# A change to a kernel

A Trainium2 kernel in raw Bass. Each change is traced through the code before it is run; then its result is given, and at the end why.

## The inputs

From the reference program:

~~~python
kernel_name = 'mk_conv_preact_d2_conv_nhwc192_42a537'
~~~

The reference program's inputs, by name, type and shape:

~~~text
x: float32 [4, 32, 32, 192]
L0_conv_W_in: float32 [192, 768]
L0_conv_conv_w: float32 [384, 1, 3, 3]
L0_conv_conv_b: float32 [384]
L0_conv_W_x: float32 [384, 44]
L0_conv_W_dt: float32 [12, 384]
L0_conv_b_dt: float32 [384]
L0_conv_A_log: float32 [384, 16]
L0_conv_D_param: float32 [384]
L0_conv_W_out: float32 [384, 192]
L0_conv_gamma: float32 [384]
L0_conv_beta: float32 [384]
L1_conv_W_in: float32 [192, 384]
L1_conv_b_in: float32 [384]
L1_conv_conv_w: float32 [384, 1, 3, 3]
L1_conv_ln_g: float32 [384]
L1_conv_ln_b: float32 [384]
L1_conv_W_out: float32 [384, 192]
L1_conv_b_out: float32 [192]
~~~

## The kernel

This version passes the check below. Parts that the changes do not touch are left out, as marked.

~~~python
from contextlib import ExitStack
import concourse.bass as bass
from concourse import mybir
F32 = mybir.dt.float32
I32 = mybir.dt.int32
ALU = mybir.AluOpType
ACT = mybir.ActivationFunctionType
AX = mybir.AxisListType
NB, HH, WW, DM = 4, 32, 32, 192
DI, NS, RK = 384, 16, 12
PX = HH * WW
NPOS = NB * PX
P = 128
CT = DI // P
MP, MT = 96, DM // 96
NX = 512
HP, WP = HH + 2, WW + 2
XD = RK + 2 * NS
GN_EPS, LN_EPS = 1e-5, 1e-5
DECAY, GAIN = 0.6, 0.4
TC = 32
NDIR = 4
SEG = NDIR * NB
# ... lines 24 to 28 left out
CHUNK_GROUP = 4
SQRT, EXP_AND_LN, SILU = 3, 6, 18
# ... lines 31 to 37 left out
def unpack(packed, columns):
    parts, at = {}, 0
    for name, n in columns.items():
        tiles = 1 if name in ("ident", "group_avg") else CT if columns is INNER else MT
        part = packed[:, at:at + n]
# ... lines 43 to 45 left out
def settle(eng, semaphore, count):
    eng.wait_ge(semaphore, 1)
    eng.wait_ge(semaphore, count)
def after(eng, semaphore, count):
    if not isinstance(count, int) or count > 0:
        eng.wait_ge(semaphore, count)
# ... lines 52 to 60 left out
def load_normalise_and_convolve(nc, t, sems, d, x, dst):
    VEC, TEN = (0, 1), 2
    ORDER = (0, TEN, 1)
    TAPS = [(i, j) for i in range(3) for j in range(3)]
    ROWS = HH // 2
    ITEMS, RING = 2 * CT, 3
    with ExitStack() as ctx:
        sem = lambda what: ctx.enter_context(nc.semaphore(f"c_{what}"))
        sb = lambda what, shape: ctx.enter_context(nc.sbuf_tensor(f"c_{what}", shape, F32))
        psum = lambda what, shape: ctx.enter_context(nc.psum_tensor(f"c_{what}", shape, F32))
        pad = [sb(f"pad{c}", [P, HP, WP]) for c in range(CT)]
        diag = sb("diag", [P, len(TAPS), P])
        stats, channel, group_mean = sb("stats", [MP, MT, 2, 6]), sb("channel", [MP, MT, 2]), sb("group_mean", [MP, MT])
# ... lines 74 to 83 stand in the diff
        inner_loaded, model_loaded, w_dt_loaded = sems.params
        cols = lambda half: slice(half * NX, (half + 1) * NX)
        item = lambda b, c, half: ITEMS * b + 2 * ORDER.index(c) + half
        @block.sync
        def _(sp):
            for b in range(NB):
                sp.dma_start(x[:, :, b, :], d["x"].rearrange("(k p) (b n) -> p k b n", p=MP, b=NB)[:, :, b, :]
                             ).then_inc(sems.x_in[b], 16)
        @block.gpsimd
        def _(pool):
            pool.memset(t.gn_eps[:, :], GN_EPS).then_inc(sems.fills, 1)
# ... lines 95 to 104 left out
        def _(pe):
            def group_means(b):
                pe.wait_ge(channel_done, MT * (b + 1))
                after(pe, std_ready, b)
                pe.matmul(group_ps[:, :], t.group_avg, channel[:, :, 0], start=True, stop=True).then_inc(group_mean_ready, 1)
            def group_variances(b):
                pe.wait_ge(group_steps, 4 * b + 4)
                pe.matmul(group_ps[:, :], t.group_avg, spread[:, :], start=True, stop=True).then_inc(group_var_ready, 1)
            def project(b):
                pe.wait_ge(normed, MT * (b + 1))
                for c in ORDER:
                    for half in range(2):
                        place = item(0, c, half) % RING
                        after(pe, ring_read, item(b, c, half) - RING + 1)
                        for k in range(MT):
                            last = pe.matmul(ring[:, place, :], t.w_in0[:, k, c * P:(c + 1) * P], x[:, k, b, cols(half)],
                                             start=(k == 0), stop=(k == MT - 1))
                        last.then_inc(ring_ready, 1)
            def convolve(b, half):
# ... lines 124 to 128 left out
                for k, (i, j) in enumerate(TAPS):
                    last = pe.matmul(conv_ps[:, half, :, :], diag[:, k, :],
# ... lines 131 to 133 left out
            def turn(b, ahead):
                project(b)
                if ahead is not None:
                    group_means(ahead)
                convolve(b, 0)
                if ahead is not None:
                    group_variances(ahead)
                convolve(b, 1)
            pe.wait_ge(model_loaded, 16)
            group_means(0)
            group_variances(0)
            turn(0, 1)
# ... lines 146 to 151 stand in the diff
                if isinstance(b, int) and b:
                    dve.wait_ge(group_steps, 4 * b)
                for k in range(MT):
                    for half in range(2):
                        dve.bn_stats(stats[:, k, half, :], x[:, k, b, cols(half)]).then_inc(stats_done, 1)
# ... lines 157 to 160 left out
            def group_spread(b):
# ... lines 162 to 169 left out
            def group_rstds(b):
# ... lines 171 to 178 left out
            def convolve(b, c, taps):
# ... lines 180 to 191 left out
            def turn(b, ahead):
# ... lines 193 to 216 left out
        def _(act):
            def load_tables(which):
                act.add_instruction(mybir.InstLoadActFuncSet(name=nc.get_next_instruction_name(), act_func_set_id=which))
# ... lines 220 to 230 left out
            def pad_image(b, c):
# ... lines 232 to 252 left out
            def turn(b, ahead):
# ... lines 254 to 268 left out
            act.wait_ge(sems.fills, 1)
            group_stds(0)
            normalise(0)
            for place, c in enumerate(ORDER):
                act.wait_ge(borders, place + 1)
                pad_image(0, c)
            turn(0, 1)
# ... lines 276 to 281 stand in the diff
        sem = lambda what: ctx.enter_context(nc.semaphore(f"ssm_{what}"))
        sb = lambda what, shape, dt=F32: ctx.enter_context(nc.sbuf_tensor(f"ssm_{what}", shape, dt))
        a_neg = sb("a_neg", [P, CT, NS])
# ... lines 285 to 294 left out
        gate = sb("gate", [P, CT, SEG, TC])
# ... lines 296 to 304 left out
        flags = sb("flags", [1, 2], I32)
        ps_y = ctx.enter_context(nc.psum_tensor("ssm_ps_y", [P, CT, SEG, TC], F32))
        ps_bc = ctx.enter_context(nc.psum_tensor("ssm_ps_bc", [P, 2, 2, SEG, TC], F32))
        ps_x = ctx.enter_context(nc.psum_tensor("ssm_ps_x", [P, SEG * TC], F32))
# ... lines 309 to 315 left out
        top_ready, flags_ready, added = sem("top_ready"), sem("flags_ready"), sem("added")
# ... lines 317 to 335 left out
        segs = lambda direction: slice(direction * NB, (direction + 1) * NB)
        before = lambda c, n: c * (NS - 1) + n - 1
        def chunks(eng, work, rest, close):
# ... lines 339 to 356 stand in the diff
            with eng.Fori(1, NS - 1, 2) as n:
                unit(n, 1)
                unit(n + 1, 0)
            unit(NS - 1, 1)
        def weigh_by_u(eng, c, k):
# ... lines 362 to 365 left out
        def _(pool):
# ... lines 367 to 380 left out
            def work(c):
# ... lines 382 to 392 left out
            def rest(c):
                for k in range(CT):
                    pool.wait_ge(scanned[0][k], 2 * c + 2)
                pool.tensor_tensor(spare[:, 1:2], seg_mask[0:1, 0, 0:1], seg_mask[0:1, 0, 0:1], ALU.mult)
                states(pool, lambda n, parity: unit(c, n, 1, before(c, n)))
            chunks(pool, work, rest, lambda c: None)
        @block.scalar
        def _(act):
# ... lines 401 to 414 left out
            def work(c):
# ... lines 416 to 431 left out
            def rest(c):
                for k in range(CT):
                    act.wait_ge(scanned[0][k], 2 * c + 2)
                states(act, lambda n, parity: unit(n, 1, before(c, n)))
# ... lines 436 to 469 left out
            def rest(c):
                spread(1, 1, 1)
                for n in range(1, NS):
                    if n + 1 < NS:
                        spread(n + 1, (n + 1) % 2, 1)
                    add_up(1, before(c, n))
            chunks(pe, work, rest, lambda c: None)
        @block.vector
        def _(dve):
# ... lines 479 to 576 left out
            def rest(c):
                for k in range(CT):
                    settle(dve, summed[0][k], c + 1)
                states(dve, lambda n, parity: unit(n, parity, 1, before(c, n)))
                for k in range(CT):
                    dve.wait_ge(summed[1][k], before(c, NS) + 1)
                    dve.wait_ge(saved[1][k], before(c, NS))
                dve.memset(spare[:, 0:1], 0.0)
            def close(c):
# ... lines 586 to 595 left out
def gate_mix_and_project(nc, t, sems, d, out, y, u):
    VEC, TEN = (0, 1), 2
    TAPS = [(i, j) for i in range(3) for j in range(3)]
    ROWS = HH // 2
    ITEMS = 2 * CT
    MIX_X = (1 + GAIN / 2) / (GAIN / 4 * (1 - DECAY ** 2))
    with ExitStack() as ctx:
        sem = lambda what: ctx.enter_context(nc.semaphore(f"t_{what}"))
        sb = lambda what, shape: ctx.enter_context(nc.sbuf_tensor(f"t_{what}", shape, F32))
        psum = lambda what, shape: ctx.enter_context(nc.psum_tensor(f"t_{what}", shape, F32))
        whole_u = u[:, :, :, :, :].rearrange("p b k h w -> p (b k h w)")
        x = whole_u[0:MP, 0:MT * NPOS].rearrange("p (k b n) -> p k b n", k=MT, b=NB)
        turned = whole_u[:, MT * NPOS:MT * NPOS + CT * PX].rearrange("p (k w h) -> p k w h", k=CT, w=WW)
        factor = whole_u[:, MT * NPOS + CT * PX:].rearrange("p (l i) -> p l i", i=WW)
# ... lines 610 to 616 stand in the diff
        group_mean, spread, group_rstd = sb("group_mean", [MP, MT]), sb("spread", [MP, MT]), sb("group_rstd", [MP, MT])
        shift, spare = sb("shift", [MP, MT]), sb("spare", [1, 64])
        mean_ps, var_ps = psum("mean_ps", [P, NX]), psum("var_ps", [P, NX])
        out_ps = psum("out_ps", [MP, MT, NX])
        ring = psum("ring", [P, 2, NX])
        conv_ps = psum("conv_ps", [P, 2, ROWS, WW])
        group_ps = conv_ps[0:MP, 0, 0, 0:MT]
        borders, diags, factors, shift_product, shift_ready = (
            sem("borders"), sem("diags"), sem("factors"), sem("shift_product"), sem("shift_ready"))
        sum_y_done, mean_ready, centred, squared = sem("sum_y_done"), sem("mean_ready"), sem("centred"), sem("squared")
# ... lines 627 to 629 left out
        xz_ready, ring_ready, ring_read = sem("xz_ready"), sem("ring_ready"), sem("ring_read")
        stats_done, channel_done, group_steps = sem("stats_done"), sem("channel_done"), sem("group_steps")
        group_mean_ready, group_var_ready, group_log, group_rstd_ready = (
            sem("group_mean_ready"), sem("group_var_ready"), sem("group_log"), sem("group_rstd_ready"))
        xn_ready = sem("xn_ready")
        taps_done = [sem(f"taps_done{c}") for c in VEC]
        conv_ready, conv_read, turned_ready = sem("conv_ready"), sem("conv_read"), sem("turned_ready")
        ema_steps = [sem("ema_w_steps"), sem("ema_h_steps")]
        mixed_rows, mixed_columns = sem("mixed_rows"), [sem(f"mixed_columns{k}") for k in range(CT)]
        block = ctx.enter_context(nc.Block())
        avg, eps = t.avg_inner[:, :], t.gn_eps[:, :]
        cols = lambda half: slice(half * NX, (half + 1) * NX)
        rows = lambda half: slice(half * ROWS, (half + 1) * ROWS)
        part = lambda b, half, k=slice(None): y[:, b, k, rows(half), :]
# ... lines 644 to 653 stand in the diff
            return 4 * b + (6 if inner(b, (NB - 2, NB - 1)) else 4 if b == NB - 2 else 2) + half
        carry_waits_dve, carry_waits_act, carry_waits_pool = wait_carriers(nc, t, spare)
        def mix_columns(eng, b, k):
            eng.wait_ge(mixed_rows, b + 1)
            eng.wait_ge(ema_steps[1], (2 * CT + 1) * (b + 1))
            if eng is nc.gpsimd:
                carry_waits_pool()
            eng.tensor_tensor(y[:, b, k, :, :], y[:, b, k, :, :], ema[1][:, k, :, :].rearrange("p w h -> p h w"), ALU.add
                              ).then_inc(mixed_columns[k], 1)
# ... lines 663 to 673 left out
        def _(pool):
            def sums_of_tiles(b, half, n):
                after(pool, mean_ready, n - 1)
                carry_waits_pool()
                here = sum_y[:, half, :]
                pool.tensor_tensor(here, line(b, half, 0), line(b, half, 1), ALU.add).then_inc(sum_y_done, 1)
                pool.wait_ge(sum_y_done, 2 * n + 1)
                carry_waits_pool()
                pool.tensor_tensor(here, here, line(b, half, 2), ALU.add).then_inc(sum_y_done, 1)
            def sums_of_squares(n):
                pool.wait_ge(squared, n + 1)
                after(pool, var_ready, n)
# ... lines 686 to 715 stand in the diff
                act.add_instruction(mybir.InstLoadActFuncSet(name=nc.get_next_instruction_name(), act_func_set_id=which))
            def squares(b, half, n):
                act.wait_ge(centred, n + 1)
                after(act, sum_square_done, 2 * n)
                act.activation(square[:, :, :], lines(b, half), ACT.Square).then_inc(squared, 1)
            def reciprocal_std(n):
                act.wait_ge(var_ready, n + 1)
                after(act, scaled, CT * n)
                act.activation(rstd[:, :], var_ps[:, :], ACT.Ln, bias=eps).then_inc(log_done, 1)
                act.wait_ge(log_done, n + 1)
                act.activation(rstd[:, :], rstd[:, :], ACT.Exp, scale=-0.5).then_inc(rstd_ready, 1)
            def silu_z(i, half):
                for c in range(CT):
                    j = z_item(0, half, c)
                    act.wait_ge(ring_ready, z_item(i, half, c) + 1)
                    after(act, gated, CT * (2 * i + half - 2) + c + 1)
                    act.activation(gate[:, half, c, :], ring[:, j % 2, :], ACT.Silu).then_inc(ring_read, 1)
            def group_rstds(i):
                act.wait_ge(group_var_ready, i + 1)
                act.activation(spread[:, :], group_ps, ACT.Ln, bias=t.gn_eps[0:MP, :]).then_inc(group_log, 1)
                act.wait_ge(group_log, i + 1)
                act.activation(group_rstd[:, :], spread[:, :], ACT.Exp, scale=-0.5).then_inc(group_rstd_ready, 1)
            def pad_image(i):
                for c in range(CT):
                    for half in range(2):
# ... lines 741 to 746 left out
                        act.activation(pad[c][:, 1 + half * ROWS:1 + (half + 1) * ROWS, 1:1 + WW],
                                       ring[:, j % 2, :].rearrange("p (h w) -> p h w", w=WW), ACT.Identity,
                                       bias=t.b_in1[:, c:c + 1]).then_inc(ring_read, 1)
            def finish_conv(i, half):
                act.wait_ge(conv_ready, 2 * i + half + 1)
                after(act, ema_steps[1], (2 * CT + 1) * i - CT - 1)
                act.activation(y[:, i, TEN, rows(half), :], conv_ps[:, half, :, :], ACT.Copy).then_inc(conv_read, 1)
                act.activation(turned[:, TEN, :, rows(half)].rearrange("p w h -> p h w"), conv_ps[:, half, :, :], ACT.Copy
                               ).then_inc(conv_read, 1)
            def exchange(i, c):
                act.wait_ge(taps_done[c], len(TAPS) * (i + 1))
                after(act, ema_steps[1], (2 * CT + 1) * i - CT - 1)
# ... lines 759 to 800 stand in the diff
                pe.wait_ge(sum_y_done, 2 * n + 2)
                after(pe, centred, n)
                pe.matmul(mean_ps[:, :], avg, sum_y[:, half, :], start=True, stop=True).then_inc(mean_ready, 1)
            def variance(n):
                pe.wait_ge(sum_square_done, 2 * n + 2)
# ... lines 806 to 812 stand in the diff
                    for k in range(MT):
                        last = pe.matmul(ring[:, j % 2, :], t.w_in0[:, k, DI + c * P:DI + (c + 1) * P], xz[:, k, cols(half)],
                                         start=(k == 0), stop=(k == MT - 1))
                    last.then_inc(ring_ready, 1)
            def project(b, half, n, w):
                after(pe, out_read, 2 * n)
                for m in range(MT):
                    for k in range(CT):
                        last = pe.matmul(out_ps[:, m, :], w[:, k, m * MP:(m + 1) * MP], part(b, half, k),
                                         start=(k == 0), stop=(k == CT - 1))
                last.then_inc(projected, 1)
            def project_gate(i, half):
                pe.wait_ge(gated, CT * (2 * i + half + 1))
                project(i, half, gate_n(i, half), t.w_out0)
            def project_final(b, half, n):
                pe.wait_ge(scaled, CT * (n + 1))
                project(b, half, n, t.w_out1)
            def group_means(i):
                pe.wait_ge(channel_done, MT * (i + 1))
                after(pe, conv_read, 4 * i)
                pe.matmul(group_ps, t.group_avg, channel[:, :, 0], start=True, stop=True).then_inc(group_mean_ready, 1)
            def group_variances(i):
                pe.wait_ge(group_steps, 4 * i + 4)
                pe.matmul(group_ps, t.group_avg, spread[:, :], start=True, stop=True).then_inc(group_var_ready, 1)
            def project_local(i, c):
# ... lines 838 to 844 stand in the diff
                    last.then_inc(ring_ready, 1)
            def convolve(i, half, taps):
                if taps.start == 0:
                    pe.wait_ge(ring_read, pad_item(i, TEN, 1) + 1)
                    pe.wait_ge(group_log, i + 1)
                    after(pe, conv_read, 4 * i)
                for k in taps:
                    di, dj = TAPS[k]
                    last = pe.matmul(conv_ps[:, half, :, :], diag[:, k, :],
                                     pad[TEN][:, half * ROWS + di:(half + 1) * ROWS + di, dj:dj + WW],
# ... lines 855 to 861 stand in the diff
                z(j, 0, (1, 2))
                z(j, 1, (0, 1))
# ... lines 864 to 926 stand in the diff
            def centre(b, half, n):
                dve.wait_ge(mean_ready, n + 1)
                dve.tensor_tensor(lines(b, half), lines(b, half), mean_ps[:, None, :].broadcast_to([P, CT, NX]), ALU.subtract
# ... lines 930 to 935 left out
            def centre_gate(j, half):
                centre(j, half, gate_n(j, half))
            def centre_final(b, half):
                centre(b, half, final_n(b, half))
            def scale_final(b, half):
                scale(b, half, final_n(b, half), t.gamma1)
            def apply_gate(j, half):
                n = gate_n(j, half)
# ... lines 944 to 950 stand in the diff
                n = gate_n(j, half)
                here = x[:, :, j, cols(half)]
                dve.wait_ge(projected, n + 1)
                dve.tensor_tensor(here, out_ps[:, :, :], here, ALU.add).then_inc(out_read, 2)
                dve.wait_ge(out_read, 2 * n + 2)
                carry_waits_dve()
                for k in range(MT):
                    dve.bn_stats(stats[:, k, half, :], x[:, k, j, cols(half)]).then_inc(stats_done, 1)
# ... lines 959 to 963 left out
            def residual_final(b, half):
                dve.wait_ge(projected, final_n(b, half) + 1)
                for m in range(MT):
                    here = x[:, m, b, cols(half)]
                    dve.scalar_tensor_tensor(here, out_ps[:, m, :], shift[:, m:m + 1], here, ALU.add, ALU.add).then_inc(out_read, 1)
            def group_spread(i):
# ... lines 970 to 974 left out
                dve.tensor_tensor(spread[:, :], spread[:, :], spread[:, :], ALU.mult).then_inc(group_steps, 1)
                dve.wait_ge(group_steps, 4 * i + 3)
# ... lines 977 to 984 stand in the diff
            def convolve(i, c, taps):
                if 0 in taps:
                    dve.wait_ge(ring_read, pad_item(i, c, 1) + 1)
                for k in taps:
                    di, dj = TAPS[k]
                    window, here = pad[c][:, di:di + HH, dj:dj + WW], y[:, i, c, :, :]
                    if k:
                        dve.wait_ge(taps_done[c], len(TAPS) * i + k)
# ... lines 993 to 997 left out
            def ema_forward(b, axis):
# ... lines 999 to 1010 left out
            def ema_backward(b, axis):
                done = (2 * CT + 1) * b + CT
                dve.wait_ge(ema_steps[axis], done)
                last = ema[axis][:, :, :, WW - 1]
                dve.tensor_scalar(last, last, 1 / (1 - DECAY ** 2), None, ALU.mult).then_inc(ema_steps[axis], 1)
                dve.wait_ge(ema_steps[axis], done + 1)
                for k in range(CT):
                    line_back = ema[axis][:, k, :, :].rearrange("p l i -> p (l i)")[:, ::-1]
                    dve.tensor_tensor_scan(line_back, zeros_first, line_back, 0.0, ALU.mult, ALU.add).then_inc(ema_steps[axis], 1)
            def mix_rows(b):
                dve.wait_ge(ema_steps[0], (2 * CT + 1) * (b + 1))
# ... lines 1022 to 1097 stand in the diff
        sem = lambda name: ctx.enter_context(nc.semaphore(name))
        sems = Names()
        sems.x_in = [sem(f"x_in{b}") for b in range(NB)]
        sems.x_again = [sem(f"x_again{b}") for b in range(NB)]
        sems.params = [sem("inner_loaded"), sem("model_loaded"), sem("w_dt_loaded")]
        sems.fills, sems.out_done = sem("fills"), sem("out_done")
        t = Names()
        t.inner_params = sb("inner_params", [P, sum(INNER.values())])
# ... lines 1106 to 1111 stand in the diff
        t.conv_w0, t.conv_w1, t.conv_b0 = inner["conv_w0"], inner["conv_w1"], inner["conv_b0"]
        t.w_x, t.a_log, t.b_dt, t.d_skip = inner["w_x"], inner["a_log"], inner["b_dt"], inner["d_skip"]
        t.w_out0, t.w_out1, t.b_in1, t.ident = inner["w_out0"], inner["w_out1"], inner["b_in1"], inner["ident"]
        t.gamma0, t.beta0, t.gamma1, t.beta1 = inner["gamma0"], inner["beta0"], inner["gamma1"], inner["beta1"]
        t.w_in0, t.w_in1, t.b_out1, t.group_avg = model["w_in0"], model["w_in1"], model["b_out1"], model["group_avg"]
        u = sb("u", [P, NB, CT, HH, WW])
        y = sb("y", [P, NB, CT, HH, WW])
        stages(nc, t, sems, d, out, u, y)
def stages(nc, t, sems, d, out, u, y):
    with nc.sbuf_tensor("xn0", [MP, MT, NB, PX], F32) as xn:
        load_normalise_and_convolve(nc, t, sems, d, xn, u)
# ... lines 1123 to 1140 left out
        return np.ascontiguousarray(np.concatenate(parts, axis=1))
# ... lines 1142 to 1151 left out
~~~

## The check

Each version is built for the chip and then run in the instruction-level simulator with its race detector on. The run must end, and the outputs must be finite and agree with the reference within bounds. A version can fail by a data race, a semaphore race, a deadlock, NaN or inf, wrong values, a read of memory that it has not written, or a refusal by the build. The simulator fills memory that was never written with NaN and refuses most reads of bytes that still belong to an earlier tile.

## Change 1, to the kernel above

~~~diff
--- before.py
+++ after.py
@@ -74,10 +74,12 @@
         spread, std, rstd, offset = (sb(what, [MP, MT]) for what in ("spread", "std", "rstd", "offset"))
         spare = sb("spare", [1, 32])
         ring, conv_ps, group_ps = psum("ring", [P, RING, NX]), psum("conv", [P, 2, ROWS, WW]), psum("group", [MP, MT])
+        z_ps = psum("z", [P, 2, NX])
         borders, diags, stats_done, channel_done = sem("borders"), sem("diags"), sem("stats_done"), sem("channel_done")
         group_mean_ready, group_steps, group_var_ready, std_ready, offset_steps, normed = (
             sem("group_mean_ready"), sem("group_steps"), sem("group_var_ready"), sem("std_ready"), sem("offset_steps"), sem("normed"))
         ring_ready, ring_read, conv_ready, finished = sem("ring_ready"), sem("ring_read"), sem("conv_ready"), sem("finished")
+        z_ready, z_read = sem("z_ready"), sem("z_read")
         taps_done = [sem(f"taps_done{c}") for c in VEC]
         block = ctx.enter_context(nc.Block())
         carry_waits_dve, carry_waits_act, carry_waits_pool = wait_carriers(nc, t, spare)
@@ -146,6 +148,14 @@
             with pe.Fori(1, NB - 1) as b:
                 turn(b, b + 1)
             turn(NB - 1, None)
+            for half in range(2):
+                for c in range(CT):
+                    j = half * CT + c
+                    after(pe, z_read, j - 1)
+                    for k in range(MT):
+                        last = pe.matmul(z_ps[:, j % 2, :], t.w_in0[:, k, DI + c * P:DI + (c + 1) * P], x[:, k, 0, cols(half)],
+                                         start=(k == 0), stop=(k == MT - 1))
+                    last.then_inc(z_ready, 1)
         @block.vector
         def _(dve):
             def channel_statistics(b):
@@ -276,6 +286,11 @@
             with act.Fori(1, NB - 1) as b:
                 turn(b, b + 1)
             turn(NB - 1, None)
+            for half in range(2):
+                for c in range(CT):
+                    j = half * CT + c
+                    act.wait_ge(z_ready, j + 1)
+                    act.activation(t.gate[:, half, c, :], z_ps[:, j % 2, :], ACT.Silu).then_inc(z_read, 1)
             act.wait_ge(w_dt_loaded, 16)
 def selective_scans(nc, t, u, y):
     with ExitStack() as ctx:
@@ -339,18 +354,21 @@
             live = [eng.alloc_register(f"live_any_{eng.engine}"), eng.alloc_register(f"live_rest_{eng.engine}")]
             for reg in live:
                 eng.reg_mov(reg, 1)
-            with eng.Fori(0, HH // CHUNK_GROUP) as group:
+            with eng.Fori(0, 2) as part:
                 with eng.If_ne(live[0], 0):
-                    with eng.Fori(0, CHUNK_GROUP) as i:
-                        c = group * CHUNK_GROUP + i
+                    with eng.Fori(0, HH // CHUNK_GROUP // 2) as group:
                         with eng.If_ne(live[0], 0):
-                            work(c)
-                            with eng.If_ne(live[1], 0):
-                                rest(c)
-                            close(c)
-                            settle(eng, flags_ready, c + 1)
-                            for j, reg in enumerate(live):
-                                eng.reg_load(reg, flags[0:1, j:j + 1])
+                            with eng.Fori(0, CHUNK_GROUP) as i:
+                                c = part * (HH // 2) + group * CHUNK_GROUP + i
+                                with eng.If_ne(live[0], 0):
+                                    work(c)
+                                    with eng.If_ne(live[1], 0):
+                                        rest(c)
+                                    close(c)
+                                    settle(eng, flags_ready, c + 1)
+                                    for j, reg in enumerate(live):
+                                        eng.reg_load(reg, flags[0:1, j:j + 1])
+                                eng.nop()
                         eng.nop()
                 eng.nop()
         def states(eng, unit):
@@ -610,7 +628,7 @@
         xz, xn = sb("xz", [MP, MT, PX]), sb("xn", [MP, MT, PX])
         pad = [sb(f"pad{c}", [P, HP, WP]) for c in range(CT)]
         diag = sb("diag", [P, len(TAPS), P])
-        square, gate = sb("square", [P, CT, NX]), sb("gate", [P, 2, CT, NX])
+        square, gate = sb("square", [P, CT, NX]), t.gate
         sum_y, sum_square, rstd = sb("sum_y", [P, 2, NX]), sb("sum_square", [P, NX]), sb("rstd", [P, NX])
         ema = [sb("ema_w", [P, CT, HH, WW]), sb("ema_h", [P, CT, WW, HH])]
         stats, channel = sb("stats", [MP, MT, 2, 6]), sb("channel", [MP, MT, 2])
@@ -644,10 +662,12 @@
         line = lambda b, half, k: part(b, half, k).rearrange("p h w -> p (h w)")
         lines = lambda b, half: part(b, half).rearrange("p k h w -> p k (h w)")
         inner = lambda image, excepted: not isinstance(image, int) or image not in excepted
+        def turn_item(i):
+            return 2 * ITEMS * i
         def z_item(j, half, c):
-            return (2 * ITEMS * j - ITEMS if inner(j, (0,)) else 0) + half * CT + c
+            return turn_item(j - 1) + (0 if inner(j, (1,)) else ITEMS) + half * CT + c
         def pad_item(i, c, half):
-            return 2 * ITEMS * i + (2 * ITEMS if inner(i, (NB - 1,)) else ITEMS) + 2 * c + half
+            return turn_item(i) + (ITEMS if inner(i, (0, NB - 1)) else 0) + 2 * c + half
         def gate_n(j, half):
             return (4 * j - 4 if inner(j, (0, 1)) else 2 * j) + half
         def final_n(b, half):
@@ -686,30 +706,27 @@
                 pool.tensor_tensor(sum_square[:, :], square[:, 0, :], square[:, 1, :], ALU.add).then_inc(sum_square_done, 1)
                 pool.wait_ge(sum_square_done, 2 * n + 1)
                 pool.tensor_tensor(sum_square[:, :], sum_square[:, :], square[:, 2, :], ALU.add).then_inc(sum_square_done, 1)
-            def turn(b, j):
-                if j is not None:
-                    for half in range(2):
-                        sums_of_tiles(j, half, gate_n(j, half))
-                    for half in range(2):
-                        sums_of_squares(gate_n(j, half))
-                if b is not None:
-                    mix_columns(pool, b, TEN)
-                    for c in range(CT):
-                        pool.wait_ge(mixed_columns[c], b + 1)
-                    for half in range(2):
-                        sums_of_tiles(b, half, final_n(b, half))
-                    for half in range(2):
-                        sums_of_squares(final_n(b, half))
-            turn(None, 0)
+            def norm(image, number):
+                for half in range(2):
+                    sums_of_tiles(image, half, number(image, half))
+                for half in range(2):
+                    sums_of_squares(number(image, half))
+            def norm_of_mixed(b):
+                mix_columns(pool, b, TEN)
+                for c in range(CT):
+                    pool.wait_ge(mixed_columns[c], b + 1)
+                norm(b, final_n)
+            norm(0, gate_n)
+            norm(1, gate_n)
             for c in range(CT):
                 pool.memset(pad[c][:, :, :], 0.0).then_inc(borders, 1)
             for k in range(len(TAPS)):
                 pool.tensor_scalar(diag[:, k, :], t.ident, t.conv_w1[:, TEN, k:k + 1], 1.0, ALU.mult, ALU.mult).then_inc(diags, 1)
-            turn(None, 1)
             with pool.Fori(1, NB - 1) as i:
-                turn(i - 1, i + 1)
-            turn(NB - 2, None)
-            turn(NB - 1, None)
+                norm(i + 1, gate_n)
+                norm_of_mixed(i - 1)
+            norm_of_mixed(NB - 2)
+            norm_of_mixed(NB - 1)
         @block.scalar
         def _(act):
             def load_tables(which):
@@ -759,42 +776,59 @@
                 carry_waits_act()
                 act.activation(turned[:, c, :, :].rearrange("p w h -> p h w"), y[:, i, c, :, :], ACT.Copy
                                ).then_inc(turned_ready, 1)
-            def gate_part(j):
+            def gate_rstds(j):
+                load_tables(EXP_AND_LN)
+                for half in range(2):
+                    reciprocal_std(gate_n(j, half))
+            def first_turn():
+                load_tables(EXP_AND_LN)
+                for half in range(2):
+                    squares(0, half, gate_n(0, half))
+                gate_rstds(0)
+                for half in range(2):
+                    squares(1, half, gate_n(1, half))
+                group_rstds(0)
                 load_tables(SILU)
-                for half in range(2):
-                    squares(j, half, gate_n(j, half))
-                    silu_z(j, half)
-                load_tables(EXP_AND_LN)
-                for half in range(2):
-                    reciprocal_std(gate_n(j, half))
-            def turn(i, b, j):
-                if j is not None:
-                    gate_part(j)
+                act.wait_ge(borders, CT)
+                pad_image(0)
+                for half in range(2):
+                    silu_z(1, half)
+                gate_rstds(1)
+                for half in range(2):
+                    finish_conv(0, half)
+                    exchange(0, half)
+                group_rstds(1)
+            def turn(i):
+                load_tables(SILU)
+                for half in range(2):
+                    squares(i + 1, half, gate_n(i + 1, half))
+                    silu_z(i + 1, half)
+                gate_rstds(i + 1)
                 pad_image(i)
-                if b is not None:
-                    squares(b, 0, final_n(b, 0))
+                squares(i - 1, 0, final_n(i - 1, 0))
                 finish_conv(i, 0)
-                if b is not None:
-                    squares(b, 1, final_n(b, 1))
-                    reciprocal_std(final_n(b, 0))
+                squares(i - 1, 1, final_n(i - 1, 1))
+                reciprocal_std(final_n(i - 1, 0))
                 exchange(i, 0)
                 finish_conv(i, 1)
-                if b is not None:
-                    reciprocal_std(final_n(b, 1))
+                reciprocal_std(final_n(i - 1, 1))
                 exchange(i, 1)
-                if j is not None:
-                    group_rstds(j)
-            gate_part(0)
-            group_rstds(0)
-            act.wait_ge(borders, CT)
-            turn(0, None, 1)
+                group_rstds(i + 1)
+            def last_turn():
+                i = NB - 1
+                pad_image(i)
+                for half in range(2):
+                    finish_conv(i, half)
+                    exchange(i, half)
+                for b in (i - 1, i):
+                    for half in range(2):
+                        squares(b, half, final_n(b, half))
+                    for half in range(2):
+                        reciprocal_std(final_n(b, half))
+            first_turn()
             with act.Fori(1, NB - 1) as i:
-                turn(i, i - 1, i + 1)
-            turn(NB - 1, NB - 2, None)
-            for half in range(2):
-                squares(NB - 1, half, final_n(NB - 1, half))
-            for half in range(2):
-                reciprocal_std(final_n(NB - 1, half))
+                turn(i)
+            last_turn()
         @block.tensor
         def _(pe):
             def mean(n, half):
@@ -806,7 +840,7 @@
                 after(pe, log_done, n)
                 pe.matmul(var_ps[:, :], avg, sum_square[:, :], start=True, stop=True).then_inc(var_ready, 1)
             def z(i, half, tiles):
-                pe.wait_ge(xz_ready, MT * (i + 1))
+                pe.wait_ge(xz_ready, MT * i)
                 for c in tiles:
                     j = z_item(0, half, c)
                     after(pe, ring_read, z_item(i, half, c) - 1)
@@ -838,7 +872,7 @@
                 pe.wait_ge(xn_ready, MT * (i + 1))
                 for half in range(2):
                     j = pad_item(0, c, half)
-                    pe.wait_ge(ring_read, pad_item(i, c, half) - 1)
+                    after(pe, ring_read, pad_item(i, c, half) - 1)
                     for k in range(MT):
                         last = pe.matmul(ring[:, j % 2, :], t.w_in1[:, k, c * P:(c + 1) * P], xn[:, k, cols(half)],
                                          start=(k == 0), stop=(k == MT - 1))
@@ -855,7 +889,37 @@
                                      start=(k == 0), stop=(k == len(TAPS) - 1))
                 if taps.stop == len(TAPS):
                     last.then_inc(conv_ready, 1)
-            def norm_and_z(j):
+            def shift_of_beta():
+                for m in range(MT):
+                    for k in range(CT):
+                        last = pe.matmul(out_ps[:, m, 0:1], t.w_out1[:, k, m * MP:(m + 1) * MP], t.beta1[:, k:k + 1],
+                                         start=(k == 0), stop=(k == CT - 1))
+                last.then_inc(shift_product, 1)
+            def first_turn():
+                shift_of_beta()
+                for half in range(2):
+                    mean(gate_n(0, half), half)
+                for half in range(2):
+                    variance(gate_n(0, half))
+                pe.wait_ge(shift_ready, 1)
+                for half in range(2):
+                    mean(gate_n(1, half), half)
+                    project_gate(0, half)
+                group_means(0)
+                group_variances(0)
+                for c in range(CT):
+                    project_local(0, c)
+                for half in range(2):
+                    z(1, half, range(CT))
+                    variance(gate_n(1, half))
+                pe.wait_ge(diags, len(TAPS))
+                for half in range(2):
+                    project_gate(1, half)
+                    convolve(0, half, range(0, 9))
+                group_means(1)
+                group_variances(1)
+            def turn(i):
+                j, b = i + 1, i - 1
                 mean(gate_n(j, 0), 0)
                 z(j, 0, (0,))
                 mean(gate_n(j, 1), 1)
@@ -864,63 +928,48 @@
                 variance(gate_n(j, 0))
                 z(j, 1, (2,))
                 variance(gate_n(j, 1))
-            def turn(i, b, j):
-                if j is not None:
-                    norm_and_z(j)
                 for c in VEC:
                     project_local(i, c)
-                if j is not None:
-                    project_gate(j, 0)
+                project_gate(j, 0)
                 project_local(i, TEN)
-                if j is not None:
-                    project_gate(j, 1)
+                project_gate(j, 1)
                 convolve(i, 0, range(0, 9))
-                if b is not None:
-                    mean(final_n(b, 0), 0)
+                mean(final_n(b, 0), 0)
                 convolve(i, 1, range(0, 2))
-                if b is not None:
-                    mean(final_n(b, 1), 1)
+                mean(final_n(b, 1), 1)
                 convolve(i, 1, range(2, 5))
-                if b is not None:
-                    variance(final_n(b, 0))
+                variance(final_n(b, 0))
                 convolve(i, 1, range(5, 9))
-                if b is not None:
-                    variance(final_n(b, 1))
-                    project_final(b, 0, final_n(b, 0))
-                if j is not None:
-                    group_means(j)
-                if b is not None:
-                    project_final(b, 1, final_n(b, 1))
-                if j is not None:
-                    group_variances(j)
-            for m in range(MT):
-                for k in range(CT):
-                    last = pe.matmul(out_ps[:, m, 0:1], t.w_out1[:, k, m * MP:(m + 1) * MP], t.beta1[:, k:k + 1],
-                                     start=(k == 0), stop=(k == CT - 1))
-            last.then_inc(shift_product, 1)
-            pe.wait_ge(shift_ready, 1)
-            norm_and_z(0)
-            for half in range(2):
-                project_gate(0, half)
-            group_means(0)
-            group_variances(0)
-            pe.wait_ge(diags, len(TAPS))
-            turn(0, None, 1)
+                variance(final_n(b, 1))
+                project_final(b, 0, final_n(b, 0))
+                group_means(j)
+                project_final(b, 1, final_n(b, 1))
+                group_variances(j)
+            def last_turn():
+                i, b = NB - 1, NB - 2
+                for c in range(CT):
+                    project_local(i, c)
+                for half in range(2):
+                    convolve(i, half, range(0, 9))
+                for half in range(2):
+                    mean(final_n(b, half), half)
+                for half in range(2):
+                    variance(final_n(b, half))
+                for half in range(2):
+                    project_final(b, half, final_n(b, half))
+                    mean(final_n(i, half), half)
+                for half in range(2):
+                    variance(final_n(i, half))
+                for half in range(2):
+                    project_final(i, half, final_n(i, half))
+            first_turn()
             with pe.Fori(1, NB - 1) as i:
-                turn(i, i - 1, i + 1)
-            turn(NB - 1, NB - 2, None)
-            last = NB - 1
-            for half in range(2):
-                mean(final_n(last, half), half)
-            for half in range(2):
-                variance(final_n(last, half))
-            for half in range(2):
-                project_final(last, half, final_n(last, half))
+                turn(i)
+            last_turn()
         @block.vector
         def _(dve):
             def normalise_for_z(b):
-                if inner(b, (0,)):
-                    dve.wait_ge(ring_ready, z_item(b - 1, 1, CT - 1) + 1)
+                after(dve, ring_ready, turn_item(b - 1))
                 for k in range(MT):
                     dve.tensor_scalar(xz[:, k, :], x[:, k, b, :], t.gn_mean[:, k, bass.ds(b, 1)], t.gn_rstd[:, k, bass.ds(b, 1)],
                                       ALU.subtract, ALU.mult).then_inc(xz_ready, 1)
@@ -944,7 +993,8 @@
                 scale(j, half, n, t.gamma0)
                 for k in range(CT):
                     here = line(j, half, k)
-                    dve.wait_ge(ring_read, z_item(j, half, k) + 1)
+                    if inner(j, (0,)):
+                        dve.wait_ge(ring_read, z_item(j, half, k) + 1)
                     dve.wait_ge(scaled, CT * n + k + 1)
                     dve.scalar_tensor_tensor(here, here, t.beta0[:, k:k + 1], gate[:, half, k, :], ALU.add, ALU.mult).then_inc(gated, 1)
             def residual_gate(j, half):
@@ -977,8 +1027,7 @@
                 dve.tensor_tensor(spread[:, :], spread[:, :], channel[:, :, 1], ALU.add).then_inc(group_steps, 1)
             def normalise_for_local(i):
                 dve.wait_ge(group_rstd_ready, i + 1)
-                if inner(i, (0,)):
-                    dve.wait_ge(ring_ready, pad_item(i - 1, CT - 1, 1) + 1)
+                after(dve, ring_ready, turn_item(i))
                 for k in range(MT):
                     dve.tensor_scalar(xn[:, k, :], x[:, k, i, :], group_mean[:, k:k + 1], group_rstd[:, k:k + 1],
                                       ALU.subtract, ALU.mult).then_inc(xn_ready, 1)
@@ -1022,76 +1071,100 @@
                 here = y[:, b, :, :, :].rearrange("p k h w -> p (k h w)")
                 dve.scalar_tensor_tensor(here, here, MIX_X, ema[0][:, :, :, :].rearrange("p k h w -> p (k h w)"), ALU.mult, ALU.add
                                          ).then_inc(mixed_rows, 1)
-            def turn(i, b, j):
-                def gate_step(step, *args):
-                    if j is not None:
-                        step(j, *args)
-                def final_step(step, *args):
-                    if b is not None:
-                        step(b, *args)
-                gate_step(normalise_for_z)
-                gate_step(centre_gate, 0)
+            def first_turn():
+                for half in range(2):
+                    centre_gate(0, half)
+                dve.wait_ge(shift_product, 1)
+                dve.tensor_tensor(shift[:, :], out_ps[:, :, 0], t.b_out1, ALU.add).then_inc(shift_ready, 1)
+                dve.memset(factor, DECAY).then_inc(factors, 1)
+                dve.wait_ge(factors, 1)
+                dve.memset(factor[:, :, 0], 0.0).then_inc(factors, 1)
+                dve.wait_ge(sems.x_again[1], 16)
+                normalise_for_z(1)
+                for half in range(2):
+                    apply_gate(0, half)
+                dve.wait_ge(sems.x_again[0], 16)
+                for half in range(2):
+                    centre_gate(1, half)
+                    residual_gate(0, half)
+                group_spread(0)
+                normalise_for_local(0)
+                convolve(0, 0, range(0, 6))
+                apply_gate(1, 0)
+                convolve(0, 0, range(6, 9))
+                apply_gate(1, 1)
+                convolve(0, 1, range(0, 2))
+                residual_gate(1, 0)
+                convolve(0, 1, range(2, 5))
+                residual_gate(1, 1)
+                group_spread(1)
+                convolve(0, 1, range(5, 9))
+            def turn(i):
+                j, b = i + 1, i - 1
+                normalise_for_z(j)
+                centre_gate(j, 0)
                 normalise_for_local(i)
-                final_step(ema_forward, 0)
-                gate_step(centre_gate, 1)
-                final_step(ema_forward, 1)
-                final_step(ema_backward, 0)
-                gate_step(apply_gate, 0)
-                final_step(ema_backward, 1)
-                gate_step(apply_gate, 1)
-                final_step(mix_rows)
-                ahead = 0 if b is not None else 3
-                convolve(i, 0, range(0, ahead))
-                gate_step(residual_gate, 0)
+                ema_forward(b, 0)
+                centre_gate(j, 1)
+                ema_forward(b, 1)
+                ema_backward(b, 0)
+                apply_gate(j, 0)
+                ema_backward(b, 1)
+                apply_gate(j, 1)
+                mix_rows(b)
+                residual_gate(j, 0)
                 for c in VEC:
-                    final_step(lambda b: mix_columns(dve, b, c))
-                convolve(i, 0, range(ahead, 5))
-                gate_step(residual_gate, 1)
-                final_step(centre_final, 0)
+                    mix_columns(dve, b, c)
+                convolve(i, 0, range(0, 5))
+                residual_gate(j, 1)
+                centre_final(b, 0)
                 convolve(i, 0, range(5, 8))
-                final_step(centre_final, 1)
+                centre_final(b, 1)
                 convolve(i, 0, range(8, 9))
                 convolve(i, 1, range(0, 2))
-                final_step(scale_final, 0)
+                scale_final(b, 0)
                 convolve(i, 1, range(2, 5))
-                final_step(scale_final, 1)
-                final_step(residual_final, 0)
-                gate_step(group_spread)
+                scale_final(b, 1)
+                residual_final(b, 0)
+                group_spread(j)
                 convolve(i, 1, range(5, 9))
-                final_step(residual_final, 1)
-            dve.memset(factor, DECAY).then_inc(factors, 1)
-            dve.wait_ge(factors, 1)
-            dve.memset(factor[:, :, 0], 0.0).then_inc(factors, 1)
-            dve.wait_ge(factors, 2)
-            dve.wait_ge(shift_product, 1)
-            dve.tensor_tensor(shift[:, :], out_ps[:, :, 0], t.b_out1, ALU.add).then_inc(shift_ready, 1)
-            dve.wait_ge(shift_ready, 1)
-            dve.wait_ge(sems.x_again[0], 16)
-            normalise_for_z(0)
-            for half in range(2):
-                centre_gate(0, half)
-            for half in range(2):
-                apply_gate(0, half)
-            for half in range(2):
-                residual_gate(0, half)
-            group_spread(0)
-            for b in range(1, NB):
+                residual_final(b, 1)
+            def last_turn():
+                i, b = NB - 1, NB - 2
+                normalise_for_local(i)
+                for axis in range(2):
+                    ema_forward(b, axis)
+                for axis in range(2):
+                    ema_backward(b, axis)
+                mix_rows(b)
+                for c in VEC:
+                    mix_columns(dve, b, c)
+                for c in VEC:
+                    convolve(i, c, range(0, 9))
+                ema_forward(i, 0)
+                centre_final(b, 0)
+                ema_forward(i, 1)
+                centre_final(b, 1)
+                for axis in range(2):
+                    ema_backward(i, axis)
+                mix_rows(i)
+                for c in VEC:
+                    mix_columns(dve, i, c)
+                scale_final(b, 0)
+                scale_final(b, 1)
+                for half in range(2):
+                    centre_final(i, half)
+                    residual_final(b, half)
+                for half in range(2):
+                    scale_final(i, half)
+                for half in range(2):
+                    residual_final(i, half)
+            first_turn()
+            for b in range(2, NB):
                 dve.wait_ge(sems.x_again[b], 16)
-            turn(0, None, 1)
             with dve.Fori(1, NB - 1) as i:
-                turn(i, i - 1, i + 1)
-            turn(NB - 1, NB - 2, None)
-            last = NB - 1
-            for axis in range(2):
-                ema_forward(last, axis)
-            for axis in range(2):
-                ema_backward(last, axis)
-            mix_rows(last)
-            for c in VEC:
-                mix_columns(dve, last, c)
-            for step in (centre_final, scale_final, residual_final):
-                for half in range(2):
-                    step(last, half)
+                turn(i)
+            last_turn()
 def build(nc, d, out):
     with ExitStack() as ctx:
         sb = lambda name, shape, dt=F32: ctx.enter_context(nc.sbuf_tensor(name, shape, dt))
@@ -1106,6 +1179,7 @@
         t.model_params = sb("model_params", [MP, sum(MODEL.values())])
         t.w_dt = sb("w_dt", [RK, DI])
         t.avg_inner = sb("avg_inner", [P, P])
+        t.gate = sb("gate", [P, 2, CT, NX])
         t.gn_eps, t.half_log_guard = sb("gn_eps", [P, 1]), sb("half_log_guard", [P, 1])
         t.gn_mean, t.gn_rstd = sb("gn_mean", [MP, MT, NB]), sb("gn_rstd", [MP, MT, NB])
         inner, model = unpack(t.inner_params, INNER), unpack(t.model_params, MODEL)
~~~

### Trace

1. Diff in order.
 - Stage one gains PSUM `z_ps` [128,2,512] and semaphores `z_ready`, `z_read`. PE gains six z products of image 0. ACT gains six Silu writes into `t.gate`.
 - The scan loop `chunks` is nested as 2 x 4 x 4.
 - In the last stage `gate` becomes the shared `t.gate`. The ring numbering `turn_item`, `z_item`, `pad_item` changes.
 - Pool now runs `norm(0)`, `norm(1)`, the pad memsets, the diagonals, then its loop.
 - ACT gets `first_turn`, `turn`, `last_turn`.
 - PE waits `xz_ready` at `MT * i`, `project_local` uses `after`, and the turns are written out.
 - DVE skips the `ring_read` wait for image 0, changes two `ring_ready` waits and reorders its turns.
 - `build` allocates `t.gate`, 12288 bytes per partition.

2. Stage-one PSUM: ring 3 banks, conv 2, group 8 bytes, z 2. With group occupying a bank of its own this is exactly 8. Should z start 8 bytes into a bank, a 512-column product would straddle two. The printed lines do not show the placement, and the Trainium skill does not say how it is chosen, so no verdict rests on it. The SBUF total cannot be formed, since many allocations are left out.

3. Does the z double buffer hold? PE item j waits `after(pe, z_read, j - 1)`. Items 0 and 1 have no wait, item 2 waits for 1 and item 5 for 4, so item j-2 has been read each time. ACT waits `z_ready` at j+1. The slots are separate 2 KiB pieces. The operand is `x[:, k, 0, ...]`, normalised before `project(0)` by the `normed` wait. Each pair opens with `start=(k == 0)`. The z handshake closes.

4. Which table serves the new Silu calls? The body of the last stage-one turn is left out. The printed lines cannot show whether SILU is still loaded there.

5. Does the scan loop cover the same chunks? c = part*16 + group*4 + i gives 0 first, 16 at part 1, and 31 last (16+12+3). Every level is guarded by `live[0]`. The coverage is unchanged.

6. Is the ring numbering consistent? With ITEMS = 6, PE issues in `first_turn` local image 0, then z image 1. `pad_item(0)` starts at 0, `z_item(1)` at 0+6 = 6. In turn i=1, `z_item(2)` starts at 12 and `pad_item(1)` at 18. In turn 2 the starts are 24 and 30. The last turn has `pad_item(3)` at 36. The bases are even, so the parity taken from `z_item(0,...)` (base -12) agrees. `normalise_for_z(2)` waits `ring_ready` 12, after z of image 1. `xz_ready` at MT*1 matches the first `normalise_for_z(1)`. This closes.

7. Are the norm numbers in step? `gate_n` gives 0,1; 2,3; 4,5; 8,9. `final_n` gives 6,7; 10,11; 12,13; 14,15. Pool's order produces 0 to 15 ascending. Gate reuse: `silu_z(1, half)` waits `gated` at c+1 and 3+c+1, which are image 0's readers.

8. Start of the last stage by hand.
 - PE: `shift_of_beta`, `mean(0)`, `mean(1)`, `variance(0)`, `variance(1)`.
 - DVE centres n=0 and 1, and ACT squares both.
 - Pool `sums_of_squares(1)` waits `var_ready` 1, which `variance(0)` gives. `variance(1)` waits `log_done` 1 from `reciprocal_std(0)`.
 - `reciprocal_std(1)` waits `scaled` 3, given by DVE's `apply_gate(0, 0)`.
 - `var_ready` reaches 2.

9. Next part: PE runs `mean(2)`, `project_gate(0,0)`, `mean(3)`, `project_gate(0,1)`. DVE alternates `centre_gate(1, half)` and `residual_gate(0, half)`. `mean(3)` needs `centred` 3, supplied after `mean(2)`. The second project needs `out_read` 2, supplied by the first residual. ACT squares n=2 (`centred` 3) and n=3 (`centred` 4, `sum_square_done` 6). No cycle appears up to here.

10. Can Pool finish `norm(1)`? It contains `sums_of_squares(2)` and `sums_of_squares(3)`. The body is `pool.wait_ge(squared, n + 1)` and `after(pool, var_ready, n)`. For n=2 the counts are `squared` 3 and `var_ready` 2, both available. For n=3 the counts are `squared` 4 and `var_ready` 3. The third `var_ready` increment comes only from `variance(gate_n(1, 0))` on PE.

11. Where does PE issue that variance? In its `first_turn` the order is `group_means(0)`, `group_variances(0)`, then `for c in range(CT): project_local(0, c)`, then `z(1, 0, range(CT))`, and only then `variance(gate_n(1, half))`. In `project_local(0, c)` the wait is `after(pe, ring_read, pad_item(i, c, half) - 1)`. For c=0 the values are -1 and 0, skipped. For c=1, half=0 it is 2-1 = 1, so PE stops until `ring_read` is 1.

12. Who raises `ring_read`? Only ACT, in `pad_image` and `silu_z`. ACT's `first_turn` runs `group_rstds(0)`, `load_tables(SILU)`, `act.wait_ge(borders, CT)`, then `pad_image(0)` and `silu_z`. Before ACT's `ring_read` can move, `borders` must be 3.

13. Who raises `borders`? Pool's `pool.memset(pad[c][:, :, :], 0.0).then_inc(borders, 1)`, three times. They stand after `norm(0, gate_n)` and `norm(1, gate_n)`. Pool is at `sums_of_squares(3)`, still inside `norm(1)`, so `borders` is 0.

14. The cycle is Pool waiting for `var_ready` 3 from PE, PE for `ring_read` 1 from ACT, and ACT for `borders` 3 from Pool. Could a later instruction slip by? Pool's stream holds the wait before the memsets, PE's holds the ring wait before the variance, and ACT's holds the borders wait before `pad_image`. The Trainium skill's PSUM page describes the ScalarE, VectorE and GpSimdE queues as strict FIFO. PE reorders only weight loads, and a semaphore wait on PE's stream holds the matmuls behind it. The old code placed the memsets after image 0's norm only, whose variances PE issued before any ring work of a local image. DVE cannot help, as it raises none of the three semaphores.

15. Remaining places. `apply_gate(0)` reads bytes written under `t.gate` in stage one, before the later block. `shift` reads `out_ps` after `shift_product`, and PE waits `shift_ready` before overwriting it. No certain earlier failure is shown by the printed lines.

16. Weighing: PSUM placement and the table set in stage one are open but unproved. The three-engine cycle in the last stage is met on every schedule, since the counts 3, 1 and 3 are fixed. The forecast is that the run stops in the last stage's first turn, with Pool, PE and ACT waiting on each other.

Verdict before the run: it deadlocks (chance of passing: 3 in 100).

### Result

The version deadlocked.

~~~text
DeadlockException: Deadlock detected!
simulate(): machine quiescent with 42 timeline(s) still parked — deadlock:
  core 0 I-2049: parked on SemWait { wait: SyncWait { sync_type: semaphore, id: 223, ant_name: Some("t_out_read"), wait_mode: sem_ge_imm, wait_value: Some(16), wait_reg: None }, receive_overhead_ns: 0 }
  core 0 I-2097: parked on SemWait { wait: SyncWait { sync_type: semaphore, id: 217, ant_name: Some("t_var_ready"), wait_mode: sem_ge_imm, wait_value: Some(3), wait_reg: None }, receive_overhead_ns: 35 }
  core 0 I-2372: parked on SemWait { wait: SyncWait { sync_type: semaphore, id: 207, ant_name: Some("t_borders"), wait_mode: sem_ge_imm, wait_value: Some(3), wait_reg: None }, receive_overhead_ns: 4 }
[cut]
~~~

## Trying a fix

Step 14 found this cycle. I-2097's `t_var_ready` 3 is Pool in `sums_of_squares(3)`; I-2372's `t_borders` 3 is ACT before `pad_image(0)`. PE's `ring_read` 1 lies in the cut. The pad memsets must precede `norm(1, gate_n)`; the diagonals may stay behind it.

~~~diff
--- before.py
+++ after.py
@@ -718,7 +718,7 @@
                 norm(b, final_n)
             norm(0, gate_n)
-            norm(1, gate_n)
             for c in range(CT):
                 pool.memset(pad[c][:, :, :], 0.0).then_inc(borders, 1)
+            norm(1, gate_n)
             for k in range(len(TAPS)):
                 pool.tensor_scalar(diag[:, k, :], t.ident, t.conv_w1[:, TEN, k:k + 1], 1.0, ALU.mult, ALU.mult).then_inc(diags, 1)
~~~

After `norm(0)` Pool raises `borders` to 3, so ACT reads the ring, PE reaches `variance(2)` and `var_ready` 3 frees `norm(1)`. PE needs `diags` only after both variances of image 1. No count or space changes. Recounting the later turns shows no second cycle. The risk is what the deadlock hid: the dropped waits on `factors` 2 and `shift_ready`, the early Silu table, and left-out lines. Chance of passing: 85 in 100.

The patched version passed the check.

The run met no other deadlock once this cycle of waits was broken; the patched version was not run on a chip. The patch cures the fault. "must precede `norm(1, gate_n)`" is too strong: the memsets have to precede only Pool's wait for `var_ready` 3, inside `sums_of_squares(3)`. What it gives up is that image 1's tile sums stood ahead of the memsets on Pool. The dropped `factors` and `shift_ready` waits passed only together with the rest.

## Why change 1 failed

The deciding rule comes from the code: an engine's stream must not place a wait before the increment that the wait itself depends on through other engines. Before the change, Pool's `turn(None, 1)` stood behind the memsets, so no wait of image 1's norm could hold `borders` back. A chip would hang too (not run), since these semaphore waits can never be met.

The trace in hindsight. The forecast was right, and by the real cause. Steps 10 to 14 decided it, and they hold: the message confirms the Pool and ACT waits with the same values, while PE's is cut. Step 2 (placement of `z_ps` in PSUM) rested on how the placement is chosen, which the printed lines do not show, and step 4 (the table loaded at the end of the left-out turn) rested on lines not printed. The build, and the patched version passing with those hunks unchanged, settle both for the check. That pass likewise finds no fault with the scan loop, ring numbering and norm order of steps 5 to 7.

To carry over. When a change moves work of a second image ahead of one-time fills on one engine, follow each wait in the moved work to the engine that satisfies it, and check that this engine does not itself depend, directly or through others, on those fills before it gives the increment.
